# A change to a kernel

A Trainium2 kernel in raw Bass. Each change is traced through the code before it is run; then its result is given, and at the end why.

## The inputs

From the reference program:

~~~python
kernel_name = 'mk_xattn_seq_d1_seqx_r2_fdf5a8'
~~~

The reference program's inputs, by name, type and shape:

~~~text
x: float32 [2, 2048, 512]
ctx_1024: float32 [2, 77, 512]
mask_BxSxS2_bk0: bool [2, 2048, 77]
L0_xattn_qn_w: float32 [512]
L0_xattn_qn_b: float32 [512]
L0_xattn_cn_w: float32 [512]
L0_xattn_cn_b: float32 [512]
L0_xattn_n2_w: float32 [512]
L0_xattn_n2_b: float32 [512]
L0_xattn_q_w: float32 [512, 512]
L0_xattn_kv_w: float32 [512, 1024]
L0_xattn_proj_w: float32 [512, 512]
L0_xattn_proj_b: float32 [512]
L0_xattn_fc1_w: float32 [512, 2048]
L0_xattn_fc1_b: float32 [2048]
L0_xattn_fc2_w: float32 [2048, 512]
L0_xattn_fc2_b: float32 [512]
~~~

## The kernel

This version passes the check below. Parts that the changes do not touch are left out, as marked.

~~~python
import concourse.bass as bass
from concourse import mybir
F32 = mybir.dt.float32
F32R = mybir.dt.float32r
U8 = mybir.dt.uint8
ALU = mybir.AluOpType
ACT = mybir.ActivationFunctionType
AX = mybir.AxisListType
P = 128
EPS = 1e-5
FLT_MAX = 3.4028234663852886e38
HI, LO = 0, 1
# ... lines 13 to 16 left out
    def plus(self, d):
        return Unit(self.q + (self.u + d) // 2, (self.u + d) % 2)
    def slot(self):
        return (self.q % 2) * 2 + self.u
class Count:
    def __init__(self, nc, name, per, start=0):
        self.sem, self.per, self.start = nc.alloc_semaphore(name), per, start
    def after(self, unit, i):
        return unit.q * (2 * self.per) + (unit.u * self.per + self.start + i + 1)
    def wait(self, eng, unit, i):
        value = self.after(unit, i)
        if isinstance(value, int) and value <= self.start:
            return
        eng.wait_ge(self.sem, value)
def build_block(nc, x, ctx, mask, qn_w, qn_b, cn_w, cn_b, n2_w, n2_b, q_w, kv_w, proj_w, proj_b,
                fc1_w, fc1_b, fc2_w, fc2_b, out):
    B, N, C = x.shape
    M = ctx.shape[1]
    HID = fc1_w.shape[1]
    H = 16
    D = C // H
    SCALE = D ** -0.5
    KT = C // P
    HG = P // D
    GM = HG * M
    UT = 2
    UN = UT * P
    NU = B * N // UN
    NC = -(-GM // P)
    CH0 = [c * (GM - P) // (NC - 1) for c in range(NC)]
    CH0[-1] = GM - P
    SB = 512
    ST = SB // P
    NS = B * N // SB
    JT = HID // P
# ... lines 52 to 58 left out
    fc1_v = fc1_w.rearrange("(k p) (j n) -> j p k n", p=P, n=P)
    fc2_v = fc2_w.rearrange("(j p) n -> j p n", p=P)
    base = 16512
    top = [base]
    def at(name, shape, dt, offset=None):
        size = 1 if dt is U8 else 4
        for s in shape[1:]:
            size *= s
        if offset is None:
            offset = top[0]
            top[0] += (size + 31) // 32 * 32
# ... lines 70 to 76 stand in the diff
    region1 = top[0]
    wq = [at(f"wq{s}", [P, KT, C], F32R) for s in "hl"]
    kbd = [at(f"kbd{s}", [P, B, KT, GM], F32R) for s in "hl"]
# ... lines 80 to 82 left out
    wp = [at(f"wp{s}", [P, KT, C], F32R) for s in "hl"]
    vbd = [at(f"vbd{s}", [P, B, KT * NC, P], F32R) for s in "hl"]
    S = at("S", [P, 2, UT, H * M], F32)
    PT = [at(f"PT{s}", [P, 2, NC, UN], F32R) for s in "hl"]
# ... lines 87 to 96 left out
    kvw = at("kvw", [P, KT, 2 * C], F32)
    qraw = at("qraw", [P, KT, C], F32)
    praw = at("praw", [P, KT, C], F32)
    cx = at("cx", [P, B, C], F32)
    cxT = at("cxT", [P, KT, B, M], F32)
# ... lines 102 to 111 left out
    w1raw = at("w1raw", [P, 2, KT, P], F32)
    w2raw = at("w2raw", [P, 2, C], F32)
    hhat = at("hhat", [P, C], F32)
    fc2b = at("fc2b", [P, C], F32)
# ... lines 116 to 120 left out
    hve = at("hve", [P, 1], F32)
    hrs = at("hrs", [P, 1], F32)
# ... lines 123 to 129 left out
    w1 = at("w1", [P, JT, 2, KT, P], F32R)
# ... lines 131 to 134 left out
    assert top[0] <= region2 and max(end0, end2) <= 229344, (top[0], region2, end0, end2)
    x2 = [x2_0, x2_1]
    hT = [hT_0, hT_1]
# ... lines 138 to 144 stand in the diff
                                                      ("rows", "ctx", "kw", "vw", "qw", "pw", "projb"))
    d_vbd = [sem("d_vbd0"), sem("d_vbd1")]
    d_x = [sem("d_x0"), sem("d_x1")]
    d_mask = [sem("d_mask0"), sem("d_mask1")]
    d_x2st = sem("d_x2st")
    p_ident, p_half, p_zero, p_crs = (sem(f"p_{n}") for n in ("ident", "half", "zero", "crs"))
    t_cols, v_cols, v_cve, v_ctx, t_ctxT, v_ctxT = (sem(n) for n in
                                                    ("t_cols", "v_cols", "v_cve", "v_ctx", "t_ctxT", "v_ctxT"))
    t_keys, a_keys, v_keys, t_vals, a_vals, v_vals = (sem(n) for n in
                                                      ("t_keys", "a_keys", "v_keys", "t_vals", "a_vals", "v_vals"))
    t_qbias, v_qbias, v_wscale, a_wq, v_wq, a_wp, v_wp = (sem(n) for n in ("t_qbias", "v_qbias", "v_wscale", "a_wq",
                                                                           "v_wq", "a_wp", "v_wp"))
    def count(name, per, start=0):
        return Count(nc, name, per, start)
    t_scores = count("t_scores", UT * KT)
    v_scores = count("v_scores", UT * KT, 2)
# ... lines 161 to 177 left out
    v_q = count("v_q", UT, 2)
    v_bn, v_mv, v_veps = count("v_bn", UT), count("v_mv", UT), count("v_veps", 1)
    p_rstd = count("p_rstd", 1)
    v_xhat = count("v_xhat", UT)
    p_projb = count("p_projb", UT)
    p_neg = count("p_neg", 1)
    counts1 = [v_scores, t_probT, v_probT, t_av, t_proj, v_res, t_q, v_q]
    d_w1 = [sem("d_w1_0"), sem("d_w1_1")]
# ... lines 186 to 195 stand in the diff
    v_glo = count("v_glo", JT)
    t_fc2 = count("t_fc2", JT * ST)
    v_out = count("v_out", ST)
    p_fc2b = count("p_fc2b", ST)
    def f32(ap):
        return ap.bitcast(F32)
    def units(lo, hi, eng, body):
        with eng.Fori(lo // 2, hi // 2) as q:
            for u in range(2):
                body(Unit(q, u))
# ... lines 206 to 218 stand in the diff
        step(static(0), first=True)
        with eng.Fori(0, (NS - 2) // 2) as i:
            step(Unit(i, 1))
            step(Unit(i + 1, 0))
        step(static(NS - 1), last=True)
    last_unit = static(NU - 1)
    s_chain = sem("v_chain")
# ... lines 226 to 233 stand in the diff
        def load_x(n):
            sp.dma_start(xr[:, bass.ds(n.slot(), 1), :, :],
                         x_v[n.u][:, bass.ds(n.q, 1), :, :]).then_inc(d_x[n.u], 16)
# ... lines 237 to 253 stand in the diff
            own = 0 if c == 0 else CH0[c - 1] + P
            r0, r1 = max(h * M, own), min((h + 1) * M, CH0[c] + P)
            if r0 < r1:
                sp.dma_start(
                    f32(vbd[part][r0 - CH0[c]:r1 - CH0[c], b, :, :]).rearrange("p (g c) n -> p g c n", c=NC)[
# ... lines 259 to 264 stand in the diff
        def step(k, more=True):
            v_res.wait(sp, k, UT - 1)
            sp.dma_start(x2_units[k.u][:, bass.ds(k.q, 1), :, :],
                         xr[:, bass.ds(k.slot(), 1), :, :]).then_inc(d_x2st, 16)
            if more:
                sp.wait_ge(d_x2st, k.q * 32 + (k.u * 16 + 16))
# ... lines 271 to 286 stand in the diff
        def store_out(s):
            v_out.wait(sp, s, ST - 1)
# ... lines 289 to 310 stand in the diff
            for s in (Unit(i, 1), Unit(i + 1, 0)):
                store_out(s)
                load_x2(s.plus(2))
# ... lines 314 to 316 left out
        for t in range(ST):
            v_out.wait(sp, static(NS - 1), t)
            sp.dma_start(out_blocks[:, NS - 1, t, :], x2[(NS - 1) % 2][:, t, :]).then_inc(d_out, 16)
        sp.wait_ge(d_out, 16 * (NS - 1 + ST))
    def gpsimd_program(pool):
# ... lines 322 to 325 left out
                           pattern=[[-1, P]], channel_multiplier=1).then_inc(p_ident, 1)
        pool.wait_ge(p_half, 1)
        def power(dst, src, n):
# ... lines 329 to 341 stand in the diff
            if front:
                may_negate(k.plus(2))
            if back:
                add_projb(0)
            if front:
# ... lines 347 to 367 stand in the diff
                    v_rsum.wait(pool, n, i)
# ... lines 369 to 403 stand in the diff
            for h2 in range(2):
                for h in range(HG):
                    r = slice(h * D, (h + 1) * D)
                    i = act.activation(kbd[HI][r, :, 2 * h2:2 * h2 + 2, h * M:(h + 1) * M].rearrange("p b g m -> p g b m"),
                                       bank[4 + h2][r, 0:4 * M].rearrange("p (g b m) -> p g b m", g=2, b=B), ACT.Copy)
            i.then_inc(a_keys, 1)
        def values_hi():
            act.wait_ge(t_vals, 1)
# ... lines 412 to 420 stand in the diff
                t_q.wait(act, f.plus(-1), UT - 1)
                act.activation(xT[HI][:, :, t * P:(t + 1) * P], bA[t][:, :].rearrange("p (k n) -> p k n", k=KT),
                               ACT.Copy).then_inc(a_xT.sem, 1)
            def q_hi(h):
                t_q.wait(act, f, h)
                for m in (2 * h, 2 * h + 1):
                    i = act.activation(qT[HI][:, m, :], bA[h][:, (m % 2) * UN:(m % 2 + 1) * UN], ACT.Identity,
                                       bias=qbias[:, m:m + 1])
# ... lines 429 to 438 left out
            def av_hi(g_):
# ... lines 440 to 442 left out
                act.activation(aT[HI][:, g_, :], bV[g_ % 2][:, 0:UN], ACT.Copy).then_inc(a_av.sem, 1)
# ... lines 444 to 456 left out
            if front:
                x_hi(0)
# ... lines 459 to 513 stand in the diff
                t_proj.wait(act, last_unit, UT - 1)
# ... lines 515 to 543 stand in the diff
        i.then_inc(s_chain, 1)
        dve.wait_ge(s_chain, 1)
        for b in range(B):
            i = dve.bn_aggr(cmv[0:M, b, :], cbn[0:M, b, :])
        i.then_inc(s_chain, 1)
        dve.wait_ge(s_chain, 2)
        dve.tensor_scalar(cve[0:M, :], cmv[0:M, :, 1], EPS, None, ALU.add).then_inc(v_cve, 1)
        dve.wait_ge(t_cols, 1)
        dve.tensor_copy(cols[:, :], bank[7][:, 0:40]).then_inc(v_cols, 1)
        dve.wait_ge(v_cols, 1)
        dve.tensor_scalar(wscale[:, :], cols[:, QNW:QNW + KT], SCALE, None, ALU.mult).then_inc(v_wscale, 1)
        dve.wait_ge(p_crs, 1)
        for b in range(B):
# ... lines 557 to 577 stand in the diff
                for h in range(HG):
                    r = slice(h * D, (h + 1) * D)
                    i = dve.tensor_tensor(*(kbd[part][r, :, 2 * h2:2 * h2 + 2, h * M:(h + 1) * M].rearrange(
                        "p b g m -> p g b m") if part == LO else
                        bank[4 + h2][r, 0:4 * M].rearrange("p (g b m) -> p g b m", g=2, b=B) for part in (LO, HI)),
                        f32(kbd[HI][r, :, 2 * h2:2 * h2 + 2, h * M:(h + 1) * M]).rearrange("p b g m -> p g b m"),
                        ALU.subtract)
            i.then_inc(v_keys, 1)
        def values_lo():
            dve.wait_ge(a_vals, 1)
# ... lines 588 to 596 stand in the diff
                if i == 0:
                    p_neg.wait(dve, s, 0)
                    t_probT.wait(dve, s.plus(-2), KT * UT - 1)
                t_scores.wait(dve, s, i)
                dve.tensor_tensor(S[:, s.u, t, g_ * GM:(g_ + 1) * GM].rearrange("p (h m) -> p h m", h=HG),
                                  bS[i % 2][:, 0:GM].rearrange("p (h m) -> p h m", h=HG),
                                  negm[:, s.u, t, :].unsqueeze(1).to_broadcast([P, HG, M]),
                                  ALU.add).then_inc(v_scores.sem, 1)
            def maximum(t):
                v_scores.wait(dve, s, (t + 1) * KT - 1)
                dve.tensor_reduce(nmax[:, s.u, t, :], S[:, s.u, t, :].rearrange("p (h m) -> p h m", h=H), AX.X,
                                  ALU.max, negate=True).then_inc(v_max.sem, 1)
            def x_lo(t):
                a_xT.wait(dve, f, t)
                v = slice(t * P, (t + 1) * P)
                dve.tensor_tensor(xT[LO][:, :, v], bA[t][:, :].rearrange("p (k n) -> p k n", k=KT),
                                  f32(xT[HI][:, :, v]), ALU.subtract).then_inc(v_xT.sem, 1)
# ... lines 614 to 632 left out
            def exp_sum():
                a_exp.wait(dve, s, 0)
                dve.tensor_reduce(esum[:, s.u, 1, :], S[:, s.u, 1, :].rearrange("p (h m) -> p h m", h=H), AX.X,
                                  ALU.add).then_inc(v_esum.sem, 1)
# ... lines 637 to 642 left out
            def stats():
                dve.wait_ge(d_x[n.u], n.q * 16 + 16)
                for t in range(UT):
                    dve.bn_stats(bnst[:, t, :], xr[:, bass.ds(n.slot(), 1), t, :]).then_inc(v_bn.sem, 1)
            def variance():
# ... lines 648 to 650 left out
                dve.tensor_scalar(veps[:, :], mv[:, :, 1], EPS, None, ALU.add).then_inc(v_veps.sem, 1)
            def normed():
                p_rstd.wait(dve, n, 0)
                for t in range(UT):
                    t_xT.wait(dve, n.plus(-1), t)
                    dve.tensor_scalar(xhat[:, t:t + 1, :], xr[:, bass.ds(n.slot(), 1), t, :], mv[:, t, 0:1],
                                      rstd[:, t:t + 1], ALU.subtract, ALU.mult).then_inc(v_xhat.sem, 1)
            def residual(t):
                t_proj.wait(dve, b, t)
# ... lines 660 to 719 stand in the diff
                q_lo(1)
# ... lines 721 to 749 stand in the diff
                              ALU.subtract).then_inc(v_w2, 1)
        def h_stats(n, t):
            if t == 0:
                dve.wait_ge(d_x2[n.u], n.q * 16 + 16)
            dve.bn_stats(hbn[:, :], x2[n.u][:, t, :]).then_inc(v_hbn.sem, 1)
        def h_variance(n, t):
            dve.bn_aggr(hmv[:, :], hbn[:, :]).then_inc(v_hmv.sem, 1)
            v_hmv.wait(dve, n, t)
            dve.tensor_scalar(hve[:, :], hmv[:, 1:2], EPS, None, ALU.add).then_inc(v_hve.sem, 1)
        def h_normed(n, t):
            p_hrs.wait(dve, n, t)
            t_hT.wait(dve, n, t - 1)
            dve.tensor_scalar(hhat[:, :], x2[n.u][:, t, :], hmv[:, 0:1], hrs[:, 0:1], ALU.subtract,
                              ALU.mult).then_inc(v_hhat.sem, 1)
        def h_norm(n, t):
            h_stats(n, t)
            v_hbn.wait(dve, n, t)
            h_variance(n, t)
            h_normed(n, t)
# ... lines 769 to 776 stand in the diff
                t_fc2.wait(dve, n, (JT - 1) * ST + t)
# ... lines 778 to 786 stand in the diff
                dve.tensor_copy(gT[HI][:, j % 4, :], g[:, :]).then_inc(v_ghi.sem, 1)
                norming = not last and j in NORMS
                if norming:
                    h_stats(s.plus(1), NORMS.index(j))
                    v_hbn.wait(dve, s.plus(1), NORMS.index(j))
# ... lines 792 to 800 stand in the diff
                if not last and j - 2 in NORMS:
                    h_lo(s.plus(1), NORMS.index(j - 2))
                if norming:
                    h_variance(s.plus(1), NORMS.index(j))
# ... lines 805 to 809 left out
    def tensor_program(pe):
        pe.wait_ge(d_rows, 16 * 7)
        pe.wait_ge(p_ident, 2)
        pe.transpose(bank[7][:, 0:40], rows[:, :], ident[0:40, 0:40]).then_inc(t_cols, 1)
# ... lines 814 to 817 left out
        i.then_inc(t_ctxT, 1)
        def q_bias():
            pe.wait_ge(v_cols, 1)
# ... lines 821 to 831 stand in the diff
                    i = pe.matmul(bank[4 + g_ // 2][:, (g_ % 2) * B * M:(g_ % 2 + 1) * B * M],
# ... lines 833 to 848 stand in the diff
                if i == 0:
                    v_q.wait(pe, s, UT - 1)
                v_scores.wait(pe, s, i - 2)
                for n, (w, d) in enumerate(PRODUCTS):
                    mm = pe.matmul(bS[i % 2][:, 0:GM], qT[d][:, g_, t * P:(t + 1) * P], kbd[w][:, s.u, g_, :],
                                   start=(n == 0), stop=(n == 2))
                mm.then_inc(t_scores.sem, 1)
# ... lines 856 to 861 stand in the diff
            def q(m):
                if m == 0:
                    v_xT.wait(pe, f, UT - 1)
                n = 0
                for c in range(KT):
                    for w, d in PRODUCTS:
                        mm = pe.matmul(bA[m // 2][:, (m % 2) * UN:(m % 2 + 1) * UN], wq[w][:, c, m * P:(m + 1) * P],
                                       xT[d][:, c, :], start=(n == 0), stop=(n == 3 * KT - 1))
                        n += 1
                if m % 2:
                    mm.then_inc(t_q.sem, 1)
            def prob_T(g_):
                for t in range(UT):
# ... lines 875 to 878 left out
                    for c in range(NC):
                        r = g_ * GM + CH0[c]
                        mm = pe.transpose(bT[i % 2][:, c * P:(c + 1) * P], S[:, b.u, t, r:r + P], ident[:, :])
                    mm.then_inc(t_probT.sem, 1)
            def av(g_):
# ... lines 884 to 889 left out
                for c in range(NC):
                    for w, d in PRODUCTS:
                        mm = pe.matmul(bV[g_ % 2][:, 0:UN], vbd[w][:, b.u, g_ * NC + c, :], PT[d][:, g_ % 2, c, :],
                                       start=(n == 0), stop=(n == 3 * NC - 1))
                        n += 1
                mm.then_inc(t_av.sem, 1)
            def proj(t):
                n = 0
                for c in range(KT):
                    if t == 0 and c in (0, KT - 1):
                        v_av.wait(pe, b, KT - 2 + (c > 0))
                    for w, d in PRODUCTS:
                        mm = pe.matmul(bV[t][:, :], aT[d][:, c, t * P:(t + 1) * P], wp[w][:, c, :],
# ... lines 903 to 912 stand in the diff
                for g_ in range(KT):
# ... lines 914 to 922 stand in the diff
                score(1, 0)
# ... lines 924 to 991 stand in the diff
                n = 0
                for c in range(KT):
                    for w, d in PRODUCTS:
                        mm = pe.matmul(bF[j % 2][:, :], w1[:, j, w, c, :], hT[s.u][d][:, c, :],
                                       start=(n == 0), stop=(n == 3 * KT - 1))
                        n += 1
                mm.then_inc(t_fc1.sem, 1)
            def fc2(n, j):
                if first:
                    pe.wait_ge(v_w2, j + 1)
                v_glo.wait(pe, n, j)
                for t in range(ST):
                    if j == 0:
                        v_out.wait(pe, n.plus(-1), t)
                    for i, (w, d) in enumerate(PRODUCTS):
                        mm = pe.matmul(bC[t][:, :], gT[d][:, j % 4, t * P:(t + 1) * P], w2[:, j, w, :],
                                       start=(j == 0 and i == 0), stop=(j == JT - 1 and i == 2))
                    mm.then_inc(t_fc2.sem, 1)
            if first:
# ... lines 1011 to 1018 stand in the diff
                    fc2(s.plus(-1), JT - 2 + j)
                if not last and j - 1 in NORMS:
                    h_T(s.plus(1), NORMS.index(j - 1))
            if first:
                pe.wait_ge(v_w2, JT)
# ... lines 1024 to 1049 left out
~~~

## The check

Each version is built for the chip and then run in the instruction-level simulator with its race detector on. The run must end, and the outputs must be finite and agree with the reference within bounds. A version can fail by a data race, a semaphore race, a deadlock, NaN or inf, wrong values, a read of memory that it has not written, or a refusal by the build. The simulator fills memory that was never written with NaN and refuses most reads of bytes that still belong to an earlier tile.

## Change 1, to the kernel above

~~~diff
--- before.py
+++ after.py
@@ -70,7 +70,6 @@
         return nc.alloc_sbuf_tensor_at(name, shape, dt, offset=offset)
     ident = at("ident", [P, P], F32)
     cols = at("cols", [P, 40], F32)
-    fc1_bias = at("fc1_bias", [P, JT], F32)
     qbias = at("qbias", [P, KT], F32)
     mhalf = at("mhalf", [P, 4], F32)
     wscale = at("wscale", [P, KT], F32)
@@ -138,7 +137,7 @@
     QNW, QNB, CNW, CNB, N2W, N2B, F1B = (4 * i for i in range(7))
     bank = [nc.alloc_psum_tensor(f"bank{i}", [P, 512], F32) for i in range(8)]
     bA, bS, bT, bV = bank[0:2], bank[2:4], bank[4:6], bank[6:8]
-    bC, bF, bX, bB = [bank[i] for i in (0, 1, 6, 7)], bank[2:4], bank[4], bank[5]
+    bC, bF, bX = [bank[i] for i in (0, 1, 6, 7)], bank[2:4], bank[4]
     def sem(name):
         return nc.alloc_semaphore(name)
     d_rows, d_ctx, d_kw, d_vw, d_qw, d_pw, d_projb = (sem(f"d_{n}") for n in
@@ -186,10 +185,10 @@
     d_w2 = [sem("d_w2_0"), sem("d_w2_1")]
     d_fc2b, d_out = sem("d_fc2b"), sem("d_out")
     d_x2 = [sem("d_x2_0"), sem("d_x2_1")]
-    t_bias, v_bias, a_w1, v_w1, a_w2, v_w2 = (sem(n) for n in ("t_bias", "v_bias", "a_w1", "v_w1", "a_w2", "v_w2"))
+    a_w1, v_w1, a_w2, v_w2 = (sem(n) for n in ("a_w1", "v_w1", "a_w2", "v_w2"))
     v_hbn, v_hmv, v_hve = count("v_hbn", ST), count("v_hmv", ST), count("v_hve", ST)
     p_hrs, v_hhat = count("p_hrs", ST), count("v_hhat", ST)
-    t_hT, a_hT, v_hT = count("t_hT", ST), count("a_hT", ST), count("v_hT", ST)
+    t_hT, a_hy, a_hT, v_hT = count("t_hT", ST), count("a_hy", ST), count("a_hT", ST), count("v_hT", ST)
     t_fc1 = count("t_fc1", JT)
     a_gelu = count("a_gelu", JT)
     v_ghi = count("v_ghi", JT)
@@ -206,13 +205,16 @@
     def static(n):
         return Unit(n // 2, n % 2)
     LOOP = (0, (NU - 4) // 2 * 2)
+    NORM2 = {NU - 4: (None, 0), NU - 3: (None, 1), NU - 2: (2, 3)}
+    W1_AHEAD = 4
     def pipeline(eng, step):
         step(static(-3), norm=True)
-        step(static(-2), front=True, norm=True, keys_too=True)
-        step(static(-1), scores=True, front=True, norm=True, values_too=True)
+        step(static(-2), front=True, norm=True, prep="q")
+        step(static(-1), scores=True, front=True, norm=True, prep="scores")
         units(*LOOP, eng, lambda k: step(k, back=True, scores=True, front=True, norm=True))
         for n in range(LOOP[1], NU):
-            step(static(n), back=True, scores=n + 1 < NU, front=n + 2 < NU, norm=n + 3 < NU, tail=n == NU - 1)
+            step(static(n), back=True, scores=n + 1 < NU, front=n + 2 < NU, norm=n + 3 < NU,
+                 norm2=NORM2.get(n, (None, None)), split=n == NU - 1)
     NORMS = [5 + 2 * t for t in range(ST)]
     assert NORMS[-1] + 2 < JT
     def blocks(eng, step):
@@ -226,8 +228,6 @@
     v_zero = sem("v_zero")
     p_less = count("p_less", 1)
     v_esum = count("v_esum", 1)
-    def bias_bank(j):
-        return bF[j] if j < 2 else bB
     def h_bank(n, t):
         return bank[t % 2] if isinstance(n.q, int) and n.q == 0 and n.u == 0 else bX
     def sync_program(sp):
@@ -237,17 +237,16 @@
         def load_mask(n):
             sp.dma_start(mask_in[:, n.u:n.u + 1, :, :],
                          mask_v[n.u][:, bass.ds(n.q, 1), :, :]).then_inc(d_mask[n.u], 16)
-        load_x(static(0))
         for i, v in enumerate((qn_w, qn_b, cn_w, cn_b, n2_w, n2_b)):
             sp.dma_start(rows[4 * i:4 * i + 4, :], v.rearrange("(k p) -> k p", p=P)).then_inc(d_rows, 16)
         sp.dma_start(rows[24:40, :], fc1_b.rearrange("(k p) -> k p", p=P)).then_inc(d_rows, 16)
-        load_x(static(1))
+        load_x(static(0))
         load_mask(static(0))
         load_mask(static(1))
         sp.dma_start(projb[:, :], proj_b.rearrange("(a c) -> a c", a=1).to_broadcast([P, C])).then_inc(d_projb, 16)
-        for n in (2, 3):
-            sp.wait_ge(d_x[n % 2], 16)
-            load_x(static(n))
+        sp.wait_ge(d_x[0], 16)
+        load_x(static(1))
+        load_x(static(2))
         sp.wait_ge(v_vals, 1)
         sp.wait_ge(p_zero, 2)
         for part, b, h, c in ((part, b, h, c) for b in range(B) for part in (HI, LO) for h in range(HG) for c in range(NC)):
@@ -259,6 +258,8 @@
                         :, :, c, h * D:(h + 1) * D],
                     f32(vtok[part][r0 - h * M:r1 - h * M, b, :]).rearrange("p (g n) -> p g n", g=KT)[
                         :, :, h * D:(h + 1) * D]).then_inc(d_vbd[b], 16)
+        sp.wait_ge(d_x[1], 16)
+        load_x(static(3))
         for n in (2, 3):
             p_neg.wait(sp, static(n - 2), 0)
             load_mask(static(n))
@@ -271,16 +272,14 @@
                 load_x(k.plus(4))
                 load_mask(k.plus(4))
         units(0, NU - 4, sp, step)
-        def load_w(j, which):
-            b = j % 2
-            if which == 1:
-                if j >= 2:
-                    sp.wait_ge(v_w1, j - 1)
-                sp.dma_start(w1raw[:, b, :, :], fc1_v[j]).then_inc(d_w1[b], 16)
-            else:
-                if j >= 2:
-                    sp.wait_ge(v_w2, j - 1)
-                sp.dma_start(w2raw[:, b, :], fc2_v[j]).then_inc(d_w2[b], 16)
+        def load_w1(j):
+            if j >= 2:
+                sp.wait_ge(v_w1, j - 1)
+            sp.dma_start(w1raw[:, j % 2, :, :], fc1_v[j]).then_inc(d_w1[j % 2], 16)
+        def load_w2(j):
+            if j >= 2:
+                sp.wait_ge(v_w2, j - 1)
+            sp.dma_start(w2raw[:, j % 2, :], fc2_v[j]).then_inc(d_w2[j % 2], 16)
         def load_x2(s):
             sp.dma_start(x2[s.u][:, :, :].unsqueeze(1),
                          x2_blocks[:, bass.ds(s.q * 2 + s.u, 1), :, :]).then_inc(d_x2[s.u], 16)
@@ -289,22 +288,23 @@
             sp.dma_start(out_blocks[:, bass.ds(s.q * 2 + s.u, 1), :, :],
                          x2[s.u][:, :, :].unsqueeze(1)).then_inc(d_out, 16)
             sp.wait_ge(d_out, s.q * 32 + (s.u * 16 + 16))
-        step(static(NU - 4), more=False)
         load_x2(static(0))
         sp.dma_start(fc2b[:, :], fc2_b.rearrange("(a c) -> a c", a=1).to_broadcast([P, C])).then_inc(d_fc2b, 16)
         for j in range(2):
-            load_w(j, 1)
-            load_w(j, 2)
-        for n in range(NU - 3, NU):
+            load_w1(j)
+            load_w2(j)
+        for n in range(NU - 4, NU - 1):
             step(static(n), more=False)
+        for j in range(2, W1_AHEAD + 2):
+            load_w1(j)
+        step(static(NU - 1), more=False)
         t_proj.wait(sp, last_unit, UT - 1)
         sp.wait_ge(d_x2st, 16 * NU)
-        load_w(2, 1)
-        load_w(2, 2)
         load_x2(static(1))
-        for j in range(3, JT):
-            load_w(j, 1)
-            load_w(j, 2)
+        for j in range(2, JT):
+            load_w2(j)
+            if j + W1_AHEAD < JT:
+                load_w1(j + W1_AHEAD)
         store_out(static(0))
         load_x2(static(2))
         with sp.Fori(0, (NS - 2) // 2 - 1) as i:
@@ -329,13 +329,16 @@
             return pool.tensor_tensor(dst, src, mhalf[0:n, 0:src.shape[1]], ALU.pow)
         pool.wait_ge(v_cve, 1)
         power(crs[0:M, :], cve[0:M, :], M).then_inc(p_crs, 1)
+        for t in vbd:
+            pool.memset(f32(t[:, :, :, :]).rearrange("p a b c -> p (a b c)"), 0.0).then_inc(p_zero, 1)
         def may_negate(n):
             pool.wait_ge(d_mask[n.u], n.q * 16 + 16)
             v_scores.wait(pool, n.plus(-2), UT * KT - 1)
         def negative(n):
             pool.tensor_scalar(negm[:, n.u, :, :], mask_in[:, n.u, :, :], -FLT_MAX, 1.0, ALU.mult,
                                ALU.mult).then_inc(p_neg.sem, 1)
-        def step(k, back=False, scores=False, front=False, norm=False, keys_too=False, values_too=False, tail=False):
+        def step(k, back=False, scores=False, front=False, norm=False, prep=None,
+                 norm2=(None, None), split=False):
             def add_projb(t):
                 v = xr[:, bass.ds(k.slot(), 1), t, :]
                 pool.tensor_tensor(v, v, projb[:, :].unsqueeze(1), ALU.add).then_inc(p_projb.sem, 1)
@@ -347,21 +350,21 @@
                 negative(k.plus(2))
             if back:
                 add_projb(1)
+            if norm2[0] is not None:
+                h_norm(static(0), norm2[0])
             if scores:
                 n = k.plus(1)
                 v_max.wait(pool, n, 1)
                 v = S[:, n.u, 1, :].rearrange("p (h m) -> p h m", h=H)
                 pool.tensor_tensor(v, v, nmax[:, n.u, 1, :].unsqueeze(2).to_broadcast([P, H, M]),
                                    ALU.add).then_inc(p_less.sem, 1)
+            if norm2[1] is not None:
+                h_norm(static(0), norm2[1])
             if norm:
                 n = k.plus(3)
                 v_veps.wait(pool, n, 0)
                 v_xhat.wait(pool, n.plus(-1), UT - 1)
                 power(rstd[:, :], veps[:, :], P).then_inc(p_rstd.sem, 1)
-                if isinstance(k.q, int) and k.q == -2:
-                    for t in vbd:
-                        pool.memset(f32(t[:, :, :, :]).rearrange("p a b c -> p (a b c)"), 0.0).then_inc(p_zero, 1)
-                    pool.wait_ge(d_projb, 16)
             if scores:
                 n = k.plus(1)
                 for i, t in enumerate((1, 0)):
@@ -369,35 +372,28 @@
                     v = S[:, n.u, t, :].rearrange("p (h m) -> p h m", h=H)
                     pool.tensor_tensor(v, v, rsum[:, n.u, t, :].unsqueeze(2).to_broadcast([P, H, M]),
                                        ALU.mult).then_inc(p_prob.sem, 1)
+            if prep == "scores":
+                pool.wait_ge(d_projb, 16)
+        def h_norm(n, t):
+            v_hve.wait(pool, n, t)
+            power(hrs[:, :], hve[:, :], P).then_inc(p_hrs.sem, 1)
+            if isinstance(n.q, int) and n.q == 0 and n.u == 0 and t == 0:
+                pool.wait_ge(d_fc2b, 16)
+            v_hhat.wait(pool, n, t)
+            v = x2[n.u][:, t, :]
+            pool.tensor_tensor(v, v, fc2b[:, :], ALU.add).then_inc(p_fc2b.sem, 1)
         pipeline(pool, step)
         def step2(s, first=False, last=False):
-            def norm(n, t):
-                v_hve.wait(pool, n, t)
-                power(hrs[:, :], hve[:, :], P).then_inc(p_hrs.sem, 1)
-            def bias(n, t):
-                v_hhat.wait(pool, n, t)
-                v = x2[n.u][:, t, :]
-                pool.tensor_tensor(v, v, fc2b[:, :], ALU.add).then_inc(p_fc2b.sem, 1)
-            if first:
-                pool.wait_ge(d_fc2b, 16)
-                for t in range(ST):
-                    norm(s, t)
-                    bias(s, t)
             for j in range(JT):
                 if not last and j in NORMS:
-                    norm(s.plus(1), NORMS.index(j))
-                    bias(s.plus(1), NORMS.index(j))
+                    h_norm(s.plus(1), NORMS.index(j))
         blocks(pool, step2)
     def scalar_program(act):
         act.dma_start(cx[0:M, :, :], ctx.rearrange("b m c -> m b c")).then_inc(d_ctx, 16)
+        act.dma_start(kvw[:, :, C:2 * C], kv_w[:, C:2 * C].rearrange("(k p) n -> p k n", p=P)).then_inc(d_vw, 16)
+        act.dma_start(kvw[:, :, 0:C], kv_w[:, 0:C].rearrange("(k p) n -> p k n", p=P)).then_inc(d_kw, 16)
         act.dma_start(qraw[:, :, :], q_w.rearrange("(k p) n -> p k n", p=P)).then_inc(d_qw, 16)
-        act.dma_start(kvw[:, :, 0:C], kv_w[:, 0:C].rearrange("(k p) n -> p k n", p=P)).then_inc(d_kw, 16)
-        act.dma_start(kvw[:, :, C:2 * C], kv_w[:, C:2 * C].rearrange("(k p) n -> p k n", p=P)).then_inc(d_vw, 16)
         act.dma_start(praw[:, :, :], proj_w.rearrange("(k p) n -> p k n", p=P)).then_inc(d_pw, 16)
-        act.wait_ge(v_wscale, 1)
-        act.wait_ge(d_qw, 16)
-        for k in range(KT):
-            act.activation(wq[HI][:, k, :], qraw[:, k, :], ACT.Copy, scale=wscale[:, k:k + 1]).then_inc(a_wq, 1)
         def keys_hi():
             act.wait_ge(t_keys, 1)
             act.wait_ge(v_zero, 2)
@@ -412,9 +408,14 @@
             for b in range(B):
                 i = act.activation(vtok[HI][0:M, b, :], bank[6 + b][0:M, :], ACT.Copy)
             i.then_inc(a_vals, 1)
-            act.wait_ge(d_pw, 16)
-            act.activation(wp[HI][:, :, :], praw[:, :, :], ACT.Copy).then_inc(a_wp, 1)
-        def step(k, back=False, scores=False, front=False, norm=False, keys_too=False, values_too=False, tail=False):
+        values_hi()
+        act.wait_ge(v_wscale, 1)
+        act.wait_ge(d_qw, 16)
+        for k in range(KT):
+            act.activation(wq[HI][:, k, :], qraw[:, k, :], ACT.Copy, scale=wscale[:, k:k + 1]).then_inc(a_wq, 1)
+        keys_hi()
+        def step(k, back=False, scores=False, front=False, norm=False, prep=None,
+                 norm2=(None, None), split=False):
             b, s, f = k, k.plus(1), k.plus(2)
             def x_hi(t):
                 t_xT.wait(act, f, t)
@@ -459,55 +460,56 @@
                 x_hi(1)
             if back:
                 prob_hi(0)
-            if tail:
+            if split:
                 w1_hi(0)
             if back:
                 prob_hi(1)
-            if tail:
-                h_hi(static(0), 0)
+            if split:
+                w1_hi(1)
+            if norm2[0] is not None:
+                h_hi(static(0), norm2[0])
             if scores:
                 exps(0, 0, 4)
+            if prep == "q":
+                act.wait_ge(v_qbias, 1)
             if front:
                 q_hi(0)
             if back:
                 av_hi(0)
                 prob_hi(2)
-            if tail:
-                h_hi(static(0), 1)
             if scores:
                 exps(0, 4, 8)
             if back:
                 av_hi(1)
                 prob_hi(3)
-            if tail:
-                h_hi(static(0), 2)
+            if split:
+                w1_hi(2)
             if scores:
                 exps(0, 8, 11)
             if back:
                 av_hi(2)
-            if tail:
-                h_hi(static(0), 3)
             if scores:
                 exp_all(1)
             if front:
                 q_hi(1)
             if back:
                 av_hi(3)
-            if values_too:
-                values_hi()
+            if prep == "scores":
+                act.wait_ge(d_pw, 16)
+                act.activation(wp[HI][:, :, :], praw[:, :, :], ACT.Copy).then_inc(a_wp, 1)
             if scores:
                 exps(0, 11, 16)
-            if keys_too:
-                keys_hi()
+            if norm2[1] is not None:
+                h_hi(static(0), norm2[1])
+            if split:
+                w1_hi(3)
         def w1_hi(j):
             act.wait_ge(d_w1[j % 2], 16 * (j // 2) + 16)
             if j == 0:
                 t_scores.wait(act, last_unit, UT * KT - 1)
-            if j == JT - 3:
+            if j == W1_AHEAD:
                 t_proj.wait(act, last_unit, UT - 1)
-            for k in range(KT):
-                i = act.activation(w1[:, j, HI, k, :], w1raw[:, j % 2, k, :], ACT.Copy, scale=cols[:, N2W + k:N2W + k + 1])
-            i.then_inc(a_w1, 1)
+            act.activation(w1[:, j, HI, :, :], w1raw[:, j % 2, :, :], ACT.Copy).then_inc(a_w1, 1)
         def w2_hi(j):
             act.wait_ge(d_w2[j % 2], 16 * (j // 2) + 16)
             if j == 0:
@@ -515,29 +517,35 @@
             act.activation(w2[:, j, HI, :], w2raw[:, j % 2, :], ACT.Copy).then_inc(a_w2, 1)
         def h_hi(n, t):
             t_hT.wait(act, n, t)
+            for k in range(KT):
+                v = h_bank(n, t)[:, k * P:(k + 1) * P]
+                i = act.activation(v, v, ACT.Identity,
+                                   bias=cols[:, N2B + k:N2B + k + 1], scale=cols[:, N2W + k:N2W + k + 1])
+            i.then_inc(a_hy.sem, 1)
+            a_hy.wait(act, n, t)
             act.activation(hT[n.u][HI][:, :, t * P:(t + 1) * P],
                            h_bank(n, t)[:, :].rearrange("p (k n) -> p k n", k=KT), ACT.Copy).then_inc(a_hT.sem, 1)
         pipeline(act, step)
         def step2(s, first=False, last=False):
             if first:
-                w1_hi(1)
                 w2_hi(0)
-                w2_hi(1)
             for j in range(JT):
                 t_fc1.wait(act, s, j)
                 v_glo.wait(act, s, j - 1)
-                act.activation(g[:, :], bF[j % 2][:, :], ACT.Gelu, bias=fc1_bias[:, j:j + 1]).then_inc(a_gelu.sem, 1)
-                if first and j + 2 < JT:
-                    w1_hi(j + 2)
-                    w2_hi(j + 2)
+                act.activation(g[:, :], bF[j % 2][:, :], ACT.Gelu, bias=cols[:, F1B + j:F1B + j + 1]).then_inc(a_gelu.sem, 1)
+                if first and j + W1_AHEAD < JT:
+                    w1_hi(j + W1_AHEAD)
+                if first and j + 1 < JT:
+                    w2_hi(j + 1)
                 if not last and j - 1 in NORMS:
                     h_hi(s.plus(1), NORMS.index(j - 1))
         blocks(act, step2)
     def vector_program(dve):
         for c in counts1:
             dve.sem_inc(c.sem, c.start)
-        for t in kbd:
-            dve.memset(f32(t[:, :, :, :]).rearrange("p a b c -> p (a b c)"), 0.0).then_inc(v_zero, 1)
+        def zero_keys(part):
+            dve.memset(f32(kbd[part][:, :, :, :]).rearrange("p a b c -> p (a b c)"), 0.0).then_inc(v_zero, 1)
+        zero_keys(HI)
         dve.wait_ge(d_ctx, 16)
         for b in range(B):
             i = dve.bn_stats(cbn[0:M, b, :], cx[0:M, b, :])
@@ -557,21 +565,23 @@
             i = dve.tensor_scalar(cx[0:M, b, :], cx[0:M, b, :], cmv[0:M, b, 0:1], crs[0:M, b:b + 1],
                                   ALU.subtract, ALU.mult)
         i.then_inc(v_ctx, 1)
+        dve.wait_ge(t_ctxT, 1)
+        for b in range(B):
+            for k in range(KT):
+                i = dve.tensor_scalar(cxT[:, k, b, :], bank[2 + b][:, k * M:(k + 1) * M],
+                                      cols[:, CNW + k:CNW + k + 1], cols[:, CNB + k:CNB + k + 1], ALU.mult, ALU.add)
+        i.then_inc(v_ctxT, 1)
+        zero_keys(LO)
         def q_weights():
-            dve.wait_ge(t_ctxT, 1)
-            for b in range(B):
-                for k in range(KT):
-                    i = dve.tensor_scalar(cxT[:, k, b, :], bank[2 + b][:, k * M:(k + 1) * M],
-                                          cols[:, CNW + k:CNW + k + 1], cols[:, CNB + k:CNB + k + 1], ALU.mult, ALU.add)
-            i.then_inc(v_ctxT, 1)
             dve.wait_ge(v_wscale, 1)
             for k in range(KT):
                 dve.wait_ge(a_wq, k + 1)
                 i = dve.scalar_tensor_tensor(out=wq[LO][:, k, :], in0=qraw[:, k, :], scalar=wscale[:, k:k + 1],
                                              in1=f32(wq[HI][:, k, :]), op0=ALU.mult, op1=ALU.subtract)
             i.then_inc(v_wq, 1)
+        def q_bias():
             dve.wait_ge(t_qbias, 1)
-            dve.tensor_scalar(qbias[:, :], bank[6][:, 0:KT], SCALE, None, ALU.mult).then_inc(v_qbias, 1)
+            dve.tensor_scalar(qbias[:, :], bank[2][:, 0:KT], SCALE, None, ALU.mult).then_inc(v_qbias, 1)
         def keys_lo():
             dve.wait_ge(a_keys, 1)
             for h2 in range(2):
@@ -588,9 +598,11 @@
             for b in range(B):
                 i = dve.tensor_tensor(vtok[LO][0:M, b, :], bank[6 + b][0:M, :], f32(vtok[HI][0:M, b, :]), ALU.subtract)
             i.then_inc(v_vals, 1)
+        def proj_weights():
             dve.wait_ge(a_wp, 1)
             dve.tensor_tensor(wp[LO][:, :, :], praw[:, :, :], f32(wp[HI][:, :, :]), ALU.subtract).then_inc(v_wp, 1)
-        def step(k, back=False, scores=False, front=False, norm=False, keys_too=False, values_too=False, tail=False):
+        def step(k, back=False, scores=False, front=False, norm=False, prep=None,
+                 norm2=(None, None), split=False):
             b, s, f, n = k, k.plus(1), k.plus(2), k.plus(3)
             def masked(t, g_):
                 i = t * KT + g_
@@ -660,60 +672,63 @@
                 p_projb.wait(dve, b, t)
                 v = xr[:, bass.ds(b.slot(), 1), t, :]
                 dve.tensor_tensor(v, bV[t][:, :].unsqueeze(1), v, ALU.add).then_inc(v_res.sem, 1)
-            if keys_too:
+            if prep == "q":
+                values_lo()
                 q_weights()
-            if front:
-                x_lo(0)
+                keys_lo()
             if scores:
                 masked(0, 0)
                 masked(0, 1)
             if front:
+                x_lo(0)
                 x_lo(1)
+            if prep == "q":
+                q_bias()
             if scores:
                 masked(0, 2)
                 masked(0, 3)
             if back:
                 prob_lo(0)
-            if tail:
-                h_norm(static(0), 0)
+            if split:
                 w1_lo(0)
+            if norm2[0] is not None:
+                h_norm(static(0), norm2[0])
             if scores:
                 masked(1, 0)
                 masked(1, 1)
                 maximum(0)
             if back:
                 prob_lo(1)
-            if tail:
-                h_lo(static(0), 0)
-                h_norm(static(0), 1)
+            if split:
+                w1_lo(1)
+            if norm2[0] is not None:
+                h_lo(static(0), norm2[0])
             if scores:
                 masked(1, 2)
                 masked(1, 3)
                 maximum(1)
+            if norm2[1] is not None:
+                h_stats(static(0), norm2[1])
             if back:
                 av_lo(0)
                 prob_lo(2)
-            if tail:
-                h_lo(static(0), 1)
-                h_norm(static(0), 2)
+            if norm2[1] is not None:
+                v_hbn.wait(dve, static(0), norm2[1])
+                h_variance(static(0), norm2[1])
             if front:
                 q_lo(0)
             if back:
                 av_lo(1)
                 prob_lo(3)
-            if tail:
-                h_lo(static(0), 2)
-                h_norm(static(0), 3)
+            if split:
+                w1_lo(2)
+            if norm2[1] is not None:
+                h_normed(static(0), norm2[1])
             if norm:
                 stats()
+                v_bn.wait(dve, n, UT - 1)
             if back:
                 av_lo(2)
-            if tail:
-                h_lo(static(0), 3)
-            if norm:
-                v_bn.wait(dve, n, UT - 1)
-            if scores:
-                exp_sum()
             if norm:
                 variance()
             if front:
@@ -721,29 +736,26 @@
             if back:
                 av_lo(3)
             if scores:
+                exp_sum()
                 recip(1)
-            if values_too:
-                values_lo()
+            if prep == "scores":
+                proj_weights()
             if norm:
                 normed()
             if back:
                 residual(0)
             if scores:
                 recip(0)
+            if norm2[1] is not None:
+                h_lo(static(0), norm2[1])
+            if split:
+                w1_lo(3)
             if back:
                 residual(1)
-            if keys_too:
-                keys_lo()
         def w1_lo(j):
-            dve.wait_ge(t_bias, j + 1)
-            dve.tensor_tensor(fc1_bias[:, j:j + 1], bias_bank(j)[:, j:j + 1], cols[:, F1B + j:F1B + j + 1],
-                              ALU.add).then_inc(v_bias, 1)
             dve.wait_ge(a_w1, j + 1)
-            for k in range(KT):
-                i = dve.scalar_tensor_tensor(out=w1[:, j, LO, k, :], in0=w1raw[:, j % 2, k, :],
-                                             scalar=cols[:, N2W + k:N2W + k + 1], in1=f32(w1[:, j, HI, k, :]),
-                                             op0=ALU.mult, op1=ALU.subtract)
-            i.then_inc(v_w1, 1)
+            dve.tensor_tensor(w1[:, j, LO, :, :], w1raw[:, j % 2, :, :], f32(w1[:, j, HI, :, :]),
+                              ALU.subtract).then_inc(v_w1, 1)
         def w2_lo(j):
             dve.wait_ge(a_w2, j + 1)
             dve.tensor_tensor(w2[:, j, LO, :], w2raw[:, j % 2, :], f32(w2[:, j, HI, :]),
@@ -769,8 +781,7 @@
         def h_lo(n, t):
             a_hT.wait(dve, n, t)
             v = slice(t * P, (t + 1) * P)
-            dve.tensor_tensor(hT[n.u][LO][:, :, v], h_bank(n, t)[:, :].rearrange("p (k n) -> p k n", k=KT),
-                              f32(hT[n.u][HI][:, :, v]), ALU.subtract).then_inc(v_hT.sem, 1)
+            dve.tensor_tensor(hT[n.u][LO][:, :, v], h_bank(n, t)[:, :].rearrange("p (k n) -> p k n", k=KT), f32(hT[n.u][HI][:, :, v]), ALU.subtract).then_inc(v_hT.sem, 1)
         pipeline(dve, step)
         def step2(s, first=False, last=False):
             def output(n, t):
@@ -778,9 +789,7 @@
                 p_fc2b.wait(dve, n, t)
                 dve.tensor_tensor(x2[n.u][:, t, :], bC[t][:, :], x2[n.u][:, t, :], ALU.add).then_inc(v_out.sem, 1)
             if first:
-                w1_lo(1)
                 w2_lo(0)
-                w2_lo(1)
             for j in range(JT):
                 a_gelu.wait(dve, s, j)
                 t_fc2.wait(dve, s, (j - 3) * ST - 1)
@@ -792,9 +801,10 @@
                 v_ghi.wait(dve, s, j)
                 dve.tensor_tensor(gT[LO][:, j % 4, :], g[:, :], f32(gT[HI][:, j % 4, :]),
                                   ALU.subtract).then_inc(v_glo.sem, 1)
-                if first and j + 2 < JT:
-                    w1_lo(j + 2)
-                    w2_lo(j + 2)
+                if first and j + W1_AHEAD < JT:
+                    w1_lo(j + W1_AHEAD)
+                if first and j + 1 < JT:
+                    w2_lo(j + 1)
                 if not first and j == 1:
                     for t in range(ST):
                         output(s.plus(-1), t)
@@ -821,11 +831,10 @@
             pe.wait_ge(d_qw, 16)
             for m in range(KT):
                 for k in range(KT):
-                    i = pe.matmul(bank[6][:, m:m + 1], qraw[:, k, m * P:(m + 1) * P], cols[:, QNB + k:QNB + k + 1],
+                    i = pe.matmul(bank[2][:, m:m + 1], qraw[:, k, m * P:(m + 1) * P], cols[:, QNB + k:QNB + k + 1],
                                   start=(k == 0), stop=(k == KT - 1))
             i.then_inc(t_qbias, 1)
         def keys():
-            pe.wait_ge(v_ctxT, 1)
             pe.wait_ge(d_kw, 16)
             for g_ in range(KT):
                 for k in range(KT):
@@ -833,16 +842,17 @@
                                   kvw[:, k, g_ * P:(g_ + 1) * P], cxT[:, k, :, :].rearrange("p b m -> p (b m)"),
                                   start=(k == 0), stop=(k == KT - 1))
             i.then_inc(t_keys, 1)
-            pe.wait_ge(v_keys, 1)
         def values():
+            pe.wait_ge(v_cols, 1)
+            pe.wait_ge(v_ctxT, 1)
             pe.wait_ge(d_vw, 16)
-            pe.wait_ge(v_qbias, 1)
             for b in range(B):
                 for k in range(KT):
                     i = pe.matmul(bank[6 + b][0:M, :], cxT[:, k, b, :], kvw[:, k, C:2 * C],
                                   start=(k == 0), stop=(k == KT - 1))
             i.then_inc(t_vals, 1)
-        def step(k, back=False, scores=False, front=False, norm=False, keys_too=False, values_too=False, tail=False):
+        def step(k, back=False, scores=False, front=False, norm=False, prep=None,
+                 norm2=(None, None), split=False):
             b, s, f = k, k.plus(1), k.plus(2)
             def score(t, g_):
                 i = t * KT + g_
@@ -856,6 +866,8 @@
             def x_T(t):
                 v_xhat.wait(pe, f, t)
                 v_q.wait(pe, f.plus(-1), t)
+                if t == 0 and norm2 == NORM2[NU - 3]:
+                    v_hT.wait(pe, static(0), 0)
                 for c in range(KT):
                     mm = pe.transpose(bA[t][:, c * P:(c + 1) * P], xhat[:, t, c * P:(c + 1) * P], ident[:, :])
                 mm.then_inc(t_xT.sem, 1)
@@ -903,10 +915,12 @@
                                        start=(n == 0), stop=(n == 3 * KT - 1))
                         n += 1
                 mm.then_inc(t_proj.sem, 1)
+            if prep == "scores":
+                pe.wait_ge(v_keys, 1)
             if front:
                 x_T(0)
                 x_T(1)
-            if keys_too:
+            if prep == "q":
                 q_bias()
                 pe.wait_ge(v_wq, 1)
             if scores:
@@ -914,9 +928,8 @@
                     score(0, g_)
             if back:
                 prob_T(0)
-            if tail:
-                bias(0)
-                bias(1)
+            if norm2[0] is not None:
+                h_T(static(0), norm2[0])
             if front:
                 q(0)
             if scores:
@@ -924,68 +937,51 @@
                 score(1, 1)
             if back:
                 prob_T(1)
-            if tail:
-                h_T(static(0), 0)
             if front:
                 q(1)
             if scores:
                 score(1, 2)
                 score(1, 3)
-            if values_too:
-                values()
             if back:
                 av(0)
                 prob_T(2)
-            if tail:
-                h_T(static(0), 1)
             if front:
                 q(2)
             if back:
                 av(1)
                 prob_T(3)
-            if tail:
-                h_T(static(0), 2)
-            if back:
                 av(2)
-            if tail:
-                h_T(static(0), 3)
             if front:
                 q(3)
             if back:
                 av(3)
+            if norm2[1] is not None:
+                h_T(static(0), norm2[1])
+            if back:
                 proj(0)
                 proj(1)
-            if keys_too:
-                keys()
-            if values_too:
+            if prep == "scores":
                 pe.wait_ge(v_vals, 1)
                 pe.wait_ge(v_wp, 1)
                 for b in range(B):
                     pe.wait_ge(d_vbd[b], 16 * 12)
-        def bias(j):
-            pe.wait_ge(d_w1[j % 2], 16 * (j // 2) + 16)
-            if j == 0:
-                v_scores.wait(pe, last_unit, UT * KT - 1)
-            if j >= 2:
-                pe.wait_ge(v_bias, j)
-            for k in range(KT):
-                mm = pe.matmul(bias_bank(j)[:, j:j + 1], w1raw[:, j % 2, k, :], cols[:, N2B + k:N2B + k + 1],
-                               start=(k == 0), stop=(k == KT - 1))
-            mm.then_inc(t_bias, 1)
         def h_T(n, t):
             v_hhat.wait(pe, n, t)
-            v_hT.wait(pe, n, t - (1 if h_bank(n, t) is bX else 2))
+            if h_bank(n, t) is bX:
+                v_hT.wait(pe, n, t - 1)
+            else:
+                v_hT.wait(pe, n, t - 2)
+                v_q.wait(pe, last_unit.plus(-1) if t == 0 else last_unit, t % 2)
             for c in range(KT):
                 mm = pe.transpose(h_bank(n, t)[:, c * P:(c + 1) * P], hhat[:, c * P:(c + 1) * P], ident[:, :])
             mm.then_inc(t_hT.sem, 1)
-        pe.wait_ge(v_cols, 1)
+        values()
+        keys()
         pipeline(pe, step)
         def step2(s, first=False, last=False):
             def fc1(j):
                 if first:
                     pe.wait_ge(v_w1, j + 1)
-                    if j == 0:
-                        pe.wait_ge(v_bias, 2)
                 if j == 0:
                     v_hT.wait(pe, s, ST - 1)
                 a_gelu.wait(pe, s, j - 2)
@@ -1011,8 +1007,6 @@
                 v_res.wait(pe, last_unit, UT - 1)
             for j in range(JT):
                 fc1(j)
-                if first and j + 2 < JT:
-                    bias(j + 2)
                 if j >= 2:
                     fc2(s, j - 2)
                 elif not first:
~~~

### Trace

1. The diff in order:
- `fc1_bias` and `bB` go, as do `t_bias` and `v_bias`. `a_hy` is new.
- `NORM2` gives x2 block 0's norms 0, 1 and (2,3) to steps NU-4, NU-3 and NU-2; `W1_AHEAD` is 4.
- SP: x loads are reordered, and load 3 moves behind the vbd copies. `load_x2(static(0))` moves before `step(NU-4)`; the w1 and w2 loads are split.
- Pool: the vbd memset moves up, the `d_projb` wait moves, and `h_norm` is called from the steps.
- ACT: values, wq and keys come before the pipeline. `h_hi` applies weight and bias in PSUM; `w1_hi` is an unscaled copy. `w1_hi(0..3)` run in the last step.
- DVE: ctxT moves up, kbd is zeroed in two parts, q bias uses bank 2, and the norm is spread out. `exp_sum` moves later.
- PE: `values()` and `keys()` come first, `bias()` goes, and h transposes use banks 0 and 1 in steps NU-4 to NU-2.

2. SP start. Unit 0 puts `d_x[0]` at 16; only after `wait_ge(d_x[0], 16)` does unit 2 add to it. Unit 3 follows `wait_ge(d_x[1], 16)`. Can the vbd copies block unit 1 or 2? Both are issued first. The copies need `v_vals`, raised by DVE's step(-2), and `p_zero` 2, raised before Pool's pipeline. Unit 3 is first read in step 0. No cycle.

3. Preparation. PE `values()` waits `v_cols`, releasing bank 7, then `v_ctxT` and `d_vw`; `keys()` fills banks 4 and 5. ACT `values_hi`, wq, then `keys_hi` with `v_zero` 2. DVE issues both zeroings before its first step. DVE's `values_lo`, `q_weights`, `keys_lo` need `a_vals`, `a_wq` and `a_keys`, all before ACT's pipeline. PE's `q_bias()` writes bank 2, whose ctxT content DVE has read under `v_ctxT`. ACT waits `v_qbias` before `q_hi(0)`. DVE reads bank 2 before `q_lo`, and `score(0,0)` waits `v_q` of unit 0. `prob_T` in banks 4 and 5 follows PE's `wait_ge(v_keys, 1)`; `av` in banks 6 and 7 follows `v_vals`.

4. Does the early vbd memset hit a buffer still used? It previously ran in step(-3), before the later uses of kvw, qraw, praw and cxT. cx was not ordered against it through PE's ctx reads either. The printed allocations put vbd in region 1, apart from these. No conflict is shown.

5. Arithmetic of the MLP input. Formerly `w1` carried N2W and `fc1_bias` carried N2B·w1. Now `h_hi` forms `scale*x + bias` with N2W and N2B, and Gelu adds `cols[:, F1B+j]`, columns 24 to 39 of 40. The result is the same. The ACT write to PSUM is fp32, and in place element for element. Is the following Copy ordered after it? `i.then_inc(a_hy.sem, 1)` and `a_hy.wait(act, n, t)` give 1, 2, 3, 4 for block 0. ScalarE is strict FIFO, as the Trainium skill's tensor engine page says, so the fourth completion covers the first three writes. DVE reads only after `a_hT`.

6. Banks 0 and 1 at the seam.
- NU-4: `h_T(0,0)` to bank 0 waits `v_q` of unit NU-2 at index 0, which is `q_lo(0)` reading bank 0. In NU-3, `x_T(0)` reuses bank 0 behind `v_hT.wait(pe, static(0), 0)`, guarded by `norm2 == NORM2[NU - 3]`, that is (None,1).
- NU-3: `h_T(0,1)` to bank 1 waits `v_q` of the last unit, index 1.
- NU-2: t=2 waits `v_hT` 1 and `v_q` index 0; t=3 waits `v_hT` 2 and index 1.
- t=0 and 1 give `v_hT` values -1 and 0, skipped by `value <= self.start`.
- `fc2` into banks 0 and 1 follows `fc1`'s wait for `v_hT` 4.

7. Does removal of `bias()` leave bank 2 unprotected for `fc1(0)`? It used to carry `v_scores.wait(pe, last_unit, ...)`. Now `fc1(0)` waits `v_w1` 1, raised by `w1_lo(0)` in DVE's last step, behind every `masked` on that FIFO engine. `v_res` of the last unit is waited as well. Closed.

8. Cycles between DVE, Pool, ACT and PE. In NU-4 DVE runs `h_stats`, `h_variance`, then `h_normed`, waiting `p_hrs`. Pool reaches `h_norm` after `p_less`, which needs `maximum(1)`, earlier on DVE. Pool then waits `v_hhat`, and nothing DVE needs before that stands behind it: `p_rstd` is needed in `normed()`, later. PE's `h_T` needs `v_hhat` and precedes proj; ACT `h_hi` closes its step; DVE `h_lo` precedes `residual(1)` and only `residual(0)`, fed by `proj(0)`, precedes it. In NU-3 PE's wait for `v_hT` 1 is thus reachable. In NU-2 Pool serves t=2 before `p_less`, as DVE does before `maximum`; PE issues `h_T(0,2)` before `score(1,0)`. t=3 waits `t_hT` 3, already on PE's way.

9. Single-slot buffers: hve is rewritten after DVE waited `p_hrs`; hrs after Pool waited `v_hhat`; hhat after `t_hT.wait(dve, n, t - 1)`. Pool's add into x2 follows `v_hhat`. Block 0 is loaded after the stores of the loop up to NU-5, each waited through `d_x2st`.

10. Weight stream. `load_w1(2..5)` wait `v_w1` 1, 2, 3, 4. `w1_lo(0..3)` all run in DVE's last step, none needing SP's `step(NU-1)`. In step2 at j=0 ACT takes w1 4, already loading, and w2 1. At j=2 it takes w1 6, whose load needs `v_w1` 5 (`w1_lo(4)`, j=0) and follows `load_w2(2)`, needing `v_w2` 1. Middle, j=7: w1 11 needs `v_w1` 10, from `w1_lo(9)` at j=5. Last, j=11: w1 15 needs 14, from j=9; w2 15 at j=14 needs `v_w2` 14, from j=12. Each parity semaphore has one load in flight.

11. w1 over phase-1 memory. One j is 2·4·128·4 = 4096 bytes, so w1[0..3] take 16384 bytes, exactly the two wq tensors if w1 begins at region1. The line setting that start is left out, but the old threshold JT-3 = 13 fits it. wq is dead once `t_scores` of the last unit is waited. From j=4 `t_proj` covers the rest, stricter than before.

12. hhat, x2_0 and hT_0 are now written one to three steps earlier. Some placement lines are left out. hhat follows w1raw and w2raw, already loaded at NU-4, and x2_0 was also loaded then. hT_0 was formerly written while back-stage buffers lived; an overlap with front buffers is not shown. `load_x2(static(1))` still waits `t_proj` and all `d_x2st`.

13. `exp_sum` behind `av_lo(3)` needs `a_exp` and ACT's `av_hi(3)`, which need no `v_esum`. `recip(1)` follows it, and Pool's `v_rsum` wait comes after its rstd. No cycle.

14. No fault was found. The riskiest access is the h transpose into banks 0 and 1 between q projections, closed by the `v_q` wait in `h_T` and the `v_hT` wait in `x_T`. The remaining doubt is the unseen placement of hT_0. The forecast is a pass.

Verdict before the run: it passes the check (chance of passing: 83 in 100).

### Result

The version passed the check.

## Why change 1 passed

A near version deadlocked:

~~~text
DeadlockException: Deadlock detected!
simulate(): machine quiescent with 29 timeline(s) still parked — deadlock:
  core 0 I-1092: parked on SemWait { wait: SyncWait { sync_type: semaphore, id: 143, ant_name: Some("t_probT"), wait_mode: sem_ge_imm, wait_value: Some(116), wait_reg: None }, receive_overhead_ns: 8 }
  core 0 I-2312: parked on SemWait { wait: SyncWait { sync_type: semaphore, id: 179, ant_name: Some("p_hrs"), wait_mode: sem_ge_imm, wait_value: Some(3), wait_reg: None }, receive_overhead_ns: 11 }
[cut]
~~~

From that version to this one:

~~~diff
--- before.py
+++ after.py
@@ -351,4 +351,6 @@
             if back:
                 add_projb(1)
+            if norm2[0] is not None:
+                h_norm(static(0), norm2[0])
             if scores:
                 n = k.plus(1)
@@ -357,7 +359,6 @@
                 pool.tensor_tensor(v, v, nmax[:, n.u, 1, :].unsqueeze(2).to_broadcast([P, H, M]),
                                    ALU.add).then_inc(p_less.sem, 1)
-            for t in norm2:
-                if t is not None:
-                    h_norm(static(0), t)
+            if norm2[1] is not None:
+                h_norm(static(0), norm2[1])
             if norm:
                 n = k.plus(3)
~~~

The easiest place to break is step NU-2, where `NORM2` gives `(2, 3)` and scores still run. On the Vector queue `h_norm(static(0), norm2[0])` stands before `masked(1, 0)` and `maximum(1)`, and its `h_normed` waits `p_hrs` for t=2, value 3. Pool therefore has to raise `p_hrs` before its own `v_max.wait(pool, n, 1)`, which `maximum(1)` satisfies. The line that keeps this right is `h_norm(static(0), norm2[0])` placed ahead of `if scores:` in Pool's step.

The near version ran both norms after the `p_less` operation. Pool then waited for `maximum(1)` while Vector, ahead of `maximum(1)`, waited for Pool's power. The printed I-2312, parked on `p_hrs` at 3, is exactly that Vector wait; Pool's half is likely in the cut part. The tensor queue would also stop, since `h_T(static(0), norm2[0])` needs `v_hhat` and precedes `score(1, 0)`. The I-1092 wait on `t_probT` is likely a follower.

The second norm may stay after `p_less`: Vector issues `h_stats(static(0), norm2[1])` only after `maximum(1)`. The rule comes from the code: each queue meets its waits in program order, so two queues must meet their mutual handshakes in a compatible order.

On a chip. No chip run of this version is shown, and a pass in the simulator leaves that open.

The trace in hindsight. The forecast was right. Step 8 decided it: "In NU-2 Pool serves t=2 before `p_less`, as DVE does before `maximum`" is the very order that the near version lacked. Recounted: `p_hrs` for t=2 is 3; `v_hT` waits for t=0 to 3 are -1, 0, 1, 2; one w1 index is 4096 bytes and four are 16384, equal to both wq tensors. Steps 11 and 12 rested on left-out placement lines for w1, x2_0 and hT_0; the pass settles those doubts for the simulator.

To carry over. When a change moves a handshake between two engines into an existing pipeline step, list each engine's waits in program order for every argument pair, here `(None, 0)`, `(None, 1)` and `(2, 3)`, and check that neither engine waits for something the other issues only after its own wait.
